# A change to a kernel

A Trainium2 kernel in Tile. Each change is traced through the code before it is run; then its result is given, and at the end why.

## The kernel

This version passes the check below.

~~~python
from contextlib import ExitStack
import concourse.bass as bass
import concourse.tile as tile
from concourse import mybir
from concourse.bass import ds, ts
from concourse.masks import make_identity
from concourse._compat import with_exitstack
FP = mybir.dt.float32
I32 = mybir.dt.int32
AF = mybir.ActivationFunctionType
ALU = mybir.AluOpType
AX = mybir.AxisListType
P = 128
TB = 512
NT = TB // P
SL = 256
NS = SL // P
EPS = 1e-5
AHEAD = 3
LAG = 2
ENG = mybir.EngineType
IN_ORDER = {ENG.PE, ENG.DVE, ENG.Activation, ENG.SP}
SYNC = mybir.DependencyInfo(mybir.DependencyClass.Sync, mybir.DependencyReason.DATA)
GROUPS = (13, 3)
@with_exitstack
def kernel_body(
    ctx: ExitStack,
    tc: tile.TileContext,
    x: bass.AP,
    decay: bass.AP,
    wqT: bass.AP,
    wvT: bass.AP,
    wgT: bass.AP,
    woT: bass.AP,
    ln_g: bass.AP,
    ln_b: bass.AP,
    gate_w: bass.AP,
    w1: bass.AP,
    b1: bass.AP,
    w2: bass.AP,
    b2: bass.AP,
    out: bass.AP,
):
    nc = tc.nc
    B, L, D = x.shape
    H = decay.shape[0]
    E, _, F = w1.shape
    NC = D // P
    NF = F // P
    NB = B * L // TB
    BPS = L // TB
    DH = D // H
    assert sum(GROUPS) == NB
    xb = x.rearrange("b (n t p) d -> (b n) p t d", t=NT, p=P)
    ob = out.rearrange("b (n t p) d -> (b n) p t d", t=NT, p=P)
    const = ctx.enter_context(tc.tile_pool(name="const", bufs=1))
    ctx.enter_context(tc.manual_schedule(engines=IN_ORDER))
    work = ctx.enter_context(tc.tile_pool(name="work", bufs=2))
    small = ctx.enter_context(tc.tile_pool(name="small", bufs=2))
    slot = ctx.enter_context(tc.tile_pool(name="slot", bufs=2))
    PACK1, PACK2 = NC * F + NF, NF * D + D
    dram = ctx.enter_context(tc.tile_pool(name="dram", bufs=1, space=bass.MemoryType.DRAM))
    ps_a = ctx.enter_context(tc.tile_pool(name="ps_a", bufs=4, space=bass.MemoryType.PSUM))
    ps_h = ctx.enter_context(tc.tile_pool(name="ps_h", bufs=3, space=bass.MemoryType.PSUM))
    ps_o = ctx.enter_context(tc.tile_pool(name="ps_o", bufs=1, space=bass.MemoryType.PSUM))
    x_tiles = {}
    def load_x(i):
        t = work.tile([P, NT, D], FP, tag="x", name=f"x_{i}", bufs=3)
        nc.sync.dma_start(out=t, in_=xb[i])
        x_tiles[i] = t
    def load_square(name, w):
        t = const.tile([P, NC, D], FP, tag=name, name=name)
        nc.scalar.dma_start(out=t, in_=w.rearrange("(c p) o -> p c o", p=P))
        return t
    load_x(0)
    lam_row = const.tile([1, H], FP, tag="lam_row", name="lam_row")
    nc.scalar.dma_start(out=lam_row, in_=decay[:, 1, :].rearrange("h x -> x h"))
    wv_sb = load_square("wv_sb", wvT)
    wg_sb = load_square("wg_sb", wgT)
    wq_sb = load_square("wq_sb", wqT)
    lng_sb = const.tile([P, NC], FP, tag="lng", name="lng_sb")
    nc.scalar.dma_start(out=lng_sb, in_=ln_g)
    lnb_sb = const.tile([P, NC], FP, tag="lnb", name="lnb_sb")
    nc.scalar.dma_start(out=lnb_sb, in_=ln_b)
    wo_sb = load_square("wo_sb", woT)
    gw_sb = const.tile([P, NC, E], FP, tag="gw", name="gw_sb")
    nc.scalar.dma_start(out=gw_sb, in_=gate_w.rearrange("(c p) e -> p c e", p=P))
    ident = const.tile([P, P], FP, tag="ident", name="ident")
    make_identity(nc, ident)
    ones = const.tile([P, P], FP, tag="ones", name="ones")
    nc.vector.memset(ones, 1.0)
    tri = const.tile([P, P], FP, tag="tri", name="tri")
    nc.gpsimd.affine_select(
        out=tri, in_=ones, compare_op=ALU.is_gt, fill=0.0, base=0,
        pattern=[[1, P]], channel_multiplier=-1,
    )
    half_neg = const.tile([P, NT, 1], FP, tag="half_neg", name="half_neg")
    nc.vector.memset(half_neg, -0.5)
    rank_sb = const.tile([P, NT, E], FP, tag="rank", name="rank_sb")
    for e in range(E):
        nc.vector.memset(rank_sb[:, :, e : e + 1], float(E - e))
    load_x(1)
    pack1 = dram.tile([E, P, PACK1], FP, tag="pack1", name="pack1")
    pack2 = dram.tile([E, P, PACK2], FP, tag="pack2", name="pack2")
    for e in range(E):
        for pack, parts in (
            (pack1, ((w1[e].rearrange("(c p) f -> p c f", p=P), NC),
                     (b1[:, ts(e, NF)].unsqueeze(1), 1))),
            (pack2, ((w2[e].rearrange("(c p) d -> p c d", p=P), NF),
                     (b2[e : e + 1].partition_broadcast(P), 1))),
        ):
            at = 0
            for src, n in parts:
                size = n * src.shape[-1]
                nc.sync.dma_start(
                    out=pack[e, :, at : at + size].rearrange("p (c f) -> p c f", c=n), in_=src
                )
                at += size
    nc.vector.tensor_scalar_mul(lng_sb, lng_sb, 0.5)
    nc.vector.tensor_scalar_mul(lnb_sb, lnb_sb, 0.5)
    lam_ch = const.tile([1, H, DH], FP, tag="lam_ch", name="lam_ch")
    nc.vector.tensor_copy(lam_ch, lam_row.unsqueeze(2).broadcast_to([1, H, DH]))
    lam_flat = lam_ch.rearrange("x h d -> x (h d)")
    lam_ps = ps_a.tile([P, TB], FP, tag="pa", name="lam_ps")
    for c in range(NC):
        nc.tensor.transpose(lam_ps[:, c : c + 1], lam_flat[:, ts(c, P)], ident[:1, :1])
    lam_col = const.tile([P, NC], FP, tag="lam_col", name="lam_col")
    nc.vector.tensor_copy(lam_col, lam_ps[:, :NC])
    lam_sb = const.tile([P, NC, TB], FP, tag="lam", name="lam_sb")
    for c in range(NC):
        nc.vector.tensor_copy(lam_sb[:, c, :], lam_col[:, c : c + 1].broadcast_to([P, TB]))
    MAXS = 4 + 14
    m_tab = const.tile([1, MAXS, E], FP, tag="m_tab", name="m_tab")
    nc.gpsimd.iota(m_tab, [[1, MAXS], [0, E]], base=0, channel_multiplier=0,
                   allow_small_or_imprecise_dtypes=True)
    e_tab = const.tile([1, MAXS, E], FP, tag="e_tab", name="e_tab")
    nc.gpsimd.iota(e_tab, [[0, MAXS], [1, E]], base=0, channel_multiplier=0,
                   allow_small_or_imprecise_dtypes=True)
    zeros = const.tile([P, 1, D], FP, tag="zeros", name="zeros")
    nc.gpsimd.memset(zeros, 0.0)
    class Group:
        def __init__(self, k, n_blocks):
            self.k, self.n_blocks = k, n_blocks
            self.cap = n_blocks * TB + SL
            self.dump = E * self.cap
            rows = self.dump + (E - 1) * SL
            self.xs = dram.tile([rows, D], FP, tag=f"xs_{k}", name=f"xs_{k}")
            self.ys = dram.tile([rows, D], FP, tag=f"ys_{k}", name=f"ys_{k}")
            self.first = const.tile([P, E], FP, tag=f"first_{k}", name=f"first_{k}")
            nc.gpsimd.iota(self.first, [[self.cap, E]], base=0, channel_multiplier=0,
                           allow_small_or_imprecise_dtypes=True)
            self.base = self.first
            self.taken = const.tile([1, E], FP, tag=f"taken_{k}", name=f"taken_{k}")
            nc.vector.memset(self.taken, 0.0)
            self.filled = []
            self.stored = []
            self.dumps = const.tile([1, MAXS, E], FP, tag=f"dumps_{k}", name=f"dumps_{k}")
            nc.vector.tensor_scalar(
                self.dumps, m_tab, float(E - 1 - MAXS), 0.0, ALU.add, ALU.max
            )
            nc.vector.tensor_scalar(
                self.dumps, self.dumps, float(SL), float(self.dump), ALU.mult, ALU.add
            )
            self.off = const.tile([1, MAXS, E], FP, tag=f"off_{k}", name=f"off_{k}")
            nc.vector.scalar_tensor_tensor(
                self.off, m_tab, float(SL), self.dumps, ALU.mult, ALU.subtract
            )
        def put(self, dma):
            key = f"xs_{self.k}"
            tc.declare_no_dep(dma.ins, group=key, reason="rows of their own")
            tc.add_to_no_dep_group(key, dma.ins)
            self.filled.append(dma.ins.name)
        def put_zeros(self, row):
            self.put(nc.gpsimd.dma_start(
                out=self.xs[ds(row, SL), :].rearrange("(t p) d -> p t d", p=P),
                in_=zeros.broadcast_to([P, NS, D]),
            ))
        def get(self, dma, writers):
            tc.add_to_no_dep_group(f"xs_{self.k}", dma.ins)
            for name in writers:
                tc.add_manual_dep(dma.ins, name, SYNC, reason="rows written before")
        def store(self, dma):
            key = f"ys_{self.k}"
            tc.declare_no_dep(
                dma.ins, group=key, keep=self.stored[-1:], reason="rows of their own"
            )
            tc.add_to_no_dep_group(key, dma.ins)
            self.stored.append(dma.ins)
    groups = [Group(k, n) for k, n in enumerate(GROUPS)]
    for m in range(E - 1):
        for gr in groups:
            gr.put_zeros(gr.dump + m * SL)
    place = {}
    for gr in groups:
        for j in range(gr.n_blocks):
            place[len(place)] = (gr, j)
    def rstd_of(var, name, eps=EPS):
        n = var.shape[1]
        r = small.tile([P, n, 1], FP, tag="rstd", name=f"rstd_{name}", bufs=4)
        nc.vector.tensor_scalar_add(r, var, eps)
        nc.gpsimd.tensor_tensor(r, r, half_neg[:, :n, :], ALU.pow)
        return r
    def row_stats(src, name):
        mv = small.tile([P, NT, 2], FP, tag="mv", name=f"mv_{name}")
        for t in range(NT):
            st = small.tile([P, 6], FP, tag="bnst", name=f"bnst_{name}_{t}", bufs=4)
            nc.vector.bn_stats(st, src(t))
            nc.vector.bn_aggr(mv[:, t, :], st)
        return mv
    def normalise(dst, src, mv, r, name):
        less = small.tile([P, 2, 1], FP, tag="less2", name=f"less_{name}")
        nc.vector.scalar_tensor_tensor(
            less, mv[:, 2:, 0:1], -1.0, r[:, 2:, :], ALU.mult, ALU.mult
        )
        for t in range(2):
            nc.vector.tensor_scalar(
                dst[:, t, :], src(t), mv[:, t, 0:1], r[:, t, :], ALU.subtract, ALU.mult
            )
        for t in range(2, NT):
            nc.scalar.activation(
                dst[:, t, :], src(t), AF.Identity, bias=less[:, t - 2, :], scale=r[:, t, :]
            )
    def columns_of(src, dst, name):
        for c in range(NC):
            pt = ps_a.tile([P, TB], FP, tag="pa", name=f"pt_{name}_{c}")
            for t in range(NT):
                nc.tensor.transpose(pt[:, ts(t, P)], src[:, t, ts(c, P)], ident)
            nc.scalar.copy(dst[:, c, :], pt)
    def project(w, xT, o, name):
        ps = ps_a.tile([P, TB], FP, tag="pa", name=name)
        for c in range(NC):
            nc.tensor.matmul(
                ps, w[:, c, ts(o, P)], xT[:, c, :], start=(c == 0), stop=(c == NC - 1)
            )
        return ps
    states = {}
    x1s, poss, wts = {}, {}, {}
    slots = []
    def attention(i):
        x_t = x_tiles.pop(i)
        xT = work.tile([P, NC, TB], FP, tag="xT", name=f"xT_{i}")
        columns_of(x_t, xT, f"x_{i}")
        yield
        state = work.tile([P, NC, TB], FP, tag="state", name=f"state_{i}")
        for o in range(NC):
            v_ps = project(wv_sb, xT, o, f"v_{i}_{o}")
            first = i % BPS == 0
            nc.vector.tensor_tensor_scan(
                state[:, o, :],
                lam_sb[:, o, :],
                v_ps,
                0.0 if first else states[i - 1][:, o, TB - 1 : TB],
                ALU.mult,
                ALU.add,
            )
        states[i] = state
        yield
        gate = work.tile([P, NC, TB], FP, tag="gate", name=f"gate_{i}")
        for o in range(NC):
            g_ps = project(wg_sb, xT, o, f"g_{i}_{o}")
            nc.scalar.activation(gate[:, o, :], g_ps, AF.Tanh, scale=0.5)
            nc.vector.scalar_tensor_tensor(
                gate[:, o, :], gate[:, o, :], 1.0, g_ps, ALU.add, ALU.mult
            )
        yield
        y = work.tile([P, NC, TB], FP, tag="y", name=f"y_{i}", bufs=1)
        for o in range(NC):
            q_ps = project(wq_sb, xT, o, f"q_{i}_{o}")
            nc.vector.tensor_tensor(y[:, o, :], q_ps, state[:, o, :], ALU.mult)
        yield
        yn = work.tile([P, NT, D], FP, tag="yn", name=f"yn_{i}", bufs=1)
        yt = []
        for t2 in range(NT // 2):
            pt = ps_a.tile([P, 2, D], FP, tag="pa", name=f"yt_{i}_{t2}")
            for u in range(2):
                for c in range(NC):
                    nc.tensor.transpose(
                        pt[:, u, ts(c, P)], y[:, c, ts(2 * t2 + u, P)], ident
                    )
            yt.append(pt)
        mv = row_stats(lambda t: yt[t // 2][:, t % 2, :], f"y{i}")
        r = rstd_of(mv[:, :, 1:2], f"y{i}")
        normalise(yn, lambda t: yt[t // 2][:, t % 2, :], mv, r, f"y{i}")
        yield
        yg = work.tile([P, NC, TB], FP, tag="yg", name=f"yg_{i}", bufs=1)
        for c in range(NC):
            pt = ps_a.tile([P, TB], FP, tag="pa", name=f"yc_{i}_{c}")
            for t in range(NT):
                nc.tensor.transpose(pt[:, ts(t, P)], yn[:, t, ts(c, P)], ident)
            nc.scalar.activation(
                yg[:, c, :], pt, AF.Identity,
                bias=lnb_sb[:, c : c + 1], scale=lng_sb[:, c : c + 1],
            )
            nc.vector.tensor_tensor(yg[:, c, :], yg[:, c, :], gate[:, c, :], ALU.mult)
        yield
        rr = work.tile([P, NT, D], FP, tag="rr", name=f"rr_{i}", bufs=1)
        for t2 in range(NT // 2):
            o_ps = ps_a.tile([P, 2, D], FP, tag="pa", name=f"ao_{i}_{t2}")
            for u in range(2):
                for c in range(NC):
                    nc.tensor.matmul(
                        o_ps[:, u, :], yg[:, c, ts(2 * t2 + u, P)], wo_sb[:, c, :],
                        start=(c == 0), stop=(c == NC - 1),
                    )
            nc.vector.tensor_tensor(
                rr[:, 2 * t2 : 2 * t2 + 2, :], o_ps, x_t[:, 2 * t2 : 2 * t2 + 2, :], ALU.add
            )
        x1 = work.tile([P, NT, D], FP, tag="x1", name=f"x1_{i}", bufs=NB)
        mv = row_stats(lambda t: rr[:, t, :], f"a{i}")
        r = rstd_of(mv[:, :, 1:2], f"a{i}")
        normalise(x1, lambda t: rr[:, t, :], mv, r, f"a{i}")
        x1s[i] = x1
        yield
        x1T = work.tile([P, NC, TB], FP, tag="x1T", name=f"x1T_{i}", bufs=1)
        columns_of(x1, x1T, f"x1_{i}")
        yield
        lg_ps = ps_a.tile([P, NT, E], FP, tag="pa", name=f"lg_{i}")
        for t in range(NT):
            for c in range(NC):
                nc.tensor.matmul(
                    lg_ps[:, t, :], x1T[:, c, ts(t, P)], gw_sb[:, c, :],
                    start=(c == 0), stop=(c == NC - 1),
                )
        def stat(name):
            return small.tile([P, NT, 1], FP, tag=name, name=f"{name}_{i}")
        def row(name):
            return small.tile([P, NT, E], FP, tag=name, name=f"{name}_{i}")
        def wide(s):
            return s.broadcast_to([P, NT, E])
        m = stat("m")
        nc.vector.tensor_reduce(m, lg_ps, AX.X, ALU.max)
        g = row("g")
        nc.vector.tensor_tensor(g, lg_ps, wide(m), ALU.subtract)
        nc.scalar.activation(g, g, AF.Exp)
        den = stat("den")
        nc.vector.tensor_reduce(den, g, AX.X, ALU.add)
        nc.vector.reciprocal(den, den)
        nc.vector.tensor_tensor(g, g, wide(den), ALU.mult)
        def largest(src, name, hot):
            top = stat(f"top{name}")
            nc.vector.tensor_reduce(top, src, AX.X, ALU.max)
            eq = row(f"eq{name}")
            nc.vector.tensor_tensor(eq, src, wide(top), ALU.is_equal)
            nc.vector.tensor_tensor(eq, eq, rank_sb, ALU.mult)
            best = stat(f"best{name}")
            nc.vector.tensor_reduce(best, eq, AX.X, ALU.max)
            nc.vector.tensor_tensor(hot, eq, wide(best), ALU.is_equal)
            return top
        hot = small.tile([P, 2, NT, E], FP, tag="hot", name=f"hot_{i}")
        top1 = largest(g, "1", hot[:, 0])
        rest = row("rest")
        nc.vector.scalar_tensor_tensor(rest, hot[:, 0], -2.0, g, ALU.mult, ALU.add)
        top2 = largest(rest, "2", hot[:, 1])
        tot = stat("tot")
        nc.vector.tensor_tensor(tot, top1, top2, ALU.add)
        nc.vector.tensor_scalar(tot, tot, 1e-8, 2.0, ALU.add, ALU.mult)
        nc.vector.reciprocal(tot, tot)
        wt = small.tile([P, 2, NT, 1], FP, tag="wt", name=f"wt_{i}", bufs=NB)
        nc.vector.tensor_tensor(wt[:, 0], top1, tot, ALU.mult)
        nc.vector.tensor_tensor(wt[:, 1], top2, tot, ALU.mult)
        wts[i] = wt
        gr, j = place[i]
        taken = row("took")
        nc.vector.tensor_tensor(taken, hot[:, 0], hot[:, 1], ALU.add)
        upto = small.tile([P, NT + 1, E], FP, tag="upto", name=f"upto_{i}")
        nc.vector.memset(upto[:, 0, :], 0.0)
        for t in range(NT):
            nc.vector.tensor_tensor(upto[:, t + 1, :], upto[:, t, :], taken[:, t, :], ALU.add)
        yield
        n_ps = ps_a.tile([P, NT + 1, E], FP, tag="pa", name=f"n_{i}")
        nc.tensor.matmul(n_ps, ones, upto, start=True, stop=False)
        nc.tensor.matmul(n_ps[:, :NT, :], tri, taken, start=False, stop=True)
        at = row("at")
        nc.vector.tensor_tensor(
            at, n_ps[:, :NT, :], gr.base.unsqueeze(1).broadcast_to([P, NT, E]), ALU.add
        )
        base = small.tile([P, E], FP, tag=f"base", name=f"base_{i}")
        nc.vector.tensor_tensor(base, n_ps[:, NT, :], gr.base, ALU.add)
        gr.base = base
        nc.vector.tensor_tensor(
            hot, hot, at.unsqueeze(1).broadcast_to([P, 2, NT, E]), ALU.mult
        )
        pos = small.tile([P, 2, NT, 1], I32, tag="pos", name=f"pos_{i}", bufs=NB)
        with nc.allow_low_precision(reason="row numbers are whole and below 2 ** 24"):
            for k in range(2):
                nc.vector.tensor_reduce(pos[:, k], hot[:, k], AX.X, ALU.add)
        poss[i] = pos
        for t in range(NT):
            for k in range(2):
                gr.put(nc.gpsimd.indirect_dma_start(
                    out=gr.xs,
                    out_offset=bass.IndirectOffsetOnAxis(ap=pos[:, k, t, :], axis=0),
                    in_=x1s[i][:, t, :],
                    in_offset=None,
                ))
        schedule(gr, j)
        yield
    def schedule(gr, j):
        last = j == gr.n_blocks - 1
        before = max(0, 4 * j - 7)
        n = 4 * gr.n_blocks + 7 - before if last else max(0, 4 * (j + 1) - 7) - before
        if n == 0:
            return
        name = f"{gr.k}_{j}"
        def vec(tag, dtype=FP):
            return small.tile([1, E], dtype, tag=f"s_{tag}", name=f"{tag}_{name}")
        def tab(tag):
            return small.tile([1, MAXS, E], FP, tag=f"s_{tag}", name=f"{tag}_{name}")[:, :n, :]
        def wide(v):
            return v.unsqueeze(1).broadcast_to([1, n, E])
        if last:
            ends = vec("ends", I32)
            nc.vector.tensor_copy(ends, gr.base[:1, :])
            for e in range(E):
                gr.put_zeros(
                    nc.values_load(
                        ends[:, e : e + 1], engines=[ENG.Pool],
                        min_val=e * gr.cap, max_val=(e + 1) * gr.cap - SL,
                    )
                )
        rows = vec("rows", I32)
        nc.vector.scalar_tensor_tensor(
            rows, gr.base[:1, :], float(SL - 1 if last else 0), gr.first[:1, :],
            ALU.add, ALU.subtract,
        )
        full = vec("full", I32)
        nc.vector.tensor_single_scalar(full, rows, SL.bit_length() - 1, ALU.logical_shift_right)
        free = vec("free")
        nc.vector.tensor_tensor(free, full, gr.taken, ALU.subtract)
        upto = vec("upto")
        nc.vector.tensor_tensor_scan(upto, ones[:1, :E], free, 0.0, ALU.mult, ALU.add)
        below = vec("below")
        nc.vector.tensor_tensor(below, upto, free, ALU.subtract)
        got = tab("got")
        nc.vector.tensor_tensor(got, wide(below), m_tab[:, :n, :], ALU.is_le)
        past = tab("past")
        nc.vector.tensor_tensor(past, wide(upto), m_tab[:, :n, :], ALU.is_le)
        nc.vector.tensor_tensor(got, got, past, ALU.subtract)
        row = vec("row")
        nc.vector.tensor_tensor(row, gr.taken, below, ALU.subtract)
        nc.vector.scalar_tensor_tensor(
            row, row, float(SL), gr.first[:1, :], ALU.mult, ALU.add
        )
        if not last:
            took = vec("take")
            nc.vector.tensor_reduce(took, got.rearrange("x m e -> x e m"), AX.X, ALU.add)
            nc.vector.tensor_tensor(gr.taken, gr.taken, took, ALU.add)
        nc.vector.tensor_tensor(past, wide(row), gr.off[:, :n, :], ALU.add)
        nc.vector.tensor_tensor(past, past, got, ALU.mult)
        at = small.tile([1, MAXS, 1], FP, tag="s_at", name=f"at_{name}")[:, :n, :]
        nc.vector.tensor_reduce(at, past, AX.X, ALU.add)
        plan = small.tile([1, 2, MAXS, 1], I32, tag="s_plan", name=f"plan_{name}", bufs=4)
        nc.vector.tensor_tensor(plan[:, 0, :n, :], at, gr.dumps[:, :n, 0:1], ALU.add)
        nc.vector.tensor_tensor(got, got, e_tab[:, :n, :], ALU.mult)
        with nc.allow_low_precision(reason="expert numbers"):
            nc.vector.tensor_reduce(plan[:, 1, :n, :], got, AX.X, ALU.add)
        for m in range(n):
            slots.append((gr, f"{name}_{m}", plan, m, gr.filled))
        gr.filled = []
    def load_slot(s):
        gr, name, plan, m, writers = s
        row = nc.values_load(
            plan[0:1, 0, m, :], engines=[ENG.SP],
            min_val=0, max_val=gr.dump + (E - 2) * SL,
        )
        e = nc.values_load(plan[0:1, 1, m, :], engines=[ENG.SP], min_val=0, max_val=E - 1)
        xg = slot.tile([P, NS, D], FP, tag="xg", name=f"xg_{name}", bufs=3)
        gr.get(
            nc.sync.dma_start(
                out=xg, in_=gr.xs[ds(row, SL), :].rearrange("(t p) d -> p t d", p=P)
            ),
            writers,
        )
        w1_t = slot.tile([P, PACK1], FP, tag="w1", name=f"w1_{name}", bufs=3)
        nc.sync.dma_start(out=w1_t, in_=pack1[ds(e, 1)].rearrange("o p n -> p (o n)"))
        return gr, name, row, xg, w1_t, e
    def load_second(name, e):
        w2_t = slot.tile([P, PACK2], FP, tag="w2", name=f"w2_{name}", bufs=3)
        nc.sync.dma_start(out=w2_t, in_=pack2[ds(e, 1)].rearrange("o p n -> p (o n)"))
        w2s[name] = w2_t
    def slot_columns(s):
        gr, name, row, xg, w1_t, e = s
        xgT = slot.tile([P, NC, SL], FP, tag="xgT", name=f"xgT_{name}")
        pt = ps_h.tile([P, NC, SL], FP, tag="ph", name=f"xt_{name}")
        for c in range(NC):
            for t in range(NS):
                nc.tensor.transpose(pt[:, c, ts(t, P)], xg[:, t, ts(c, P)], ident)
        nc.vector.tensor_copy(xgT, pt)
        return gr, name, row, xgT, w1_t
    def slot_hidden(s):
        gr, name, row, xgT, w1_t = s
        b1_t = w1_t[:, NC * F :]
        w1_t = w1_t[:, : NC * F].rearrange("p (c f) -> p c f", c=NC)
        hT = slot.tile([P, NF, SL], FP, tag="hT", name=f"hT_{name}")
        for f2 in range(NF // 2):
            ph = ps_h.tile([P, 2, SL], FP, tag="ph", name=f"ph_{name}_{f2}")
            for u in range(2):
                f = 2 * f2 + u
                for c in range(NC):
                    nc.tensor.matmul(
                        ph[:, u, :], w1_t[:, c, ts(f, P)], xgT[:, c, :],
                        start=(c == 0), stop=(c == NC - 1),
                    )
            for u in range(2):
                f = 2 * f2 + u
                nc.scalar.activation(
                    hT[:, f, :], ph[:, u, :], AF.Relu, bias=b1_t[:, f : f + 1]
                )
        return gr, name, row, hT
    def slot_out(s):
        gr, name, row, hT = s
        w2_t = w2s.pop(name)
        b2_t = w2_t[:, NF * D :].unsqueeze(1)
        w2_t = w2_t[:, : NF * D].rearrange("p (c d) -> p c d", c=NF)
        y = slot.tile([P, NS, D], FP, tag="ysl", name=f"ysl_{name}")
        po = ps_o.tile([P, NS, D], FP, tag="po", name=f"po_{name}")
        for t in range(NS):
            for f in range(NF):
                nc.tensor.matmul(
                    po[:, t, :], hT[:, f, ts(t, P)], w2_t[:, f, :],
                    start=(f == 0), stop=(f == NF - 1),
                )
        nc.vector.tensor_tensor(y, po, b2_t.broadcast_to([P, NS, D]), ALU.add)
        return gr, row, y
    def store_slot(s):
        gr, row, y = s
        gr.store(nc.sync.dma_start(
            out=gr.ys[ds(row, SL), :].rearrange("(t p) d -> p t d", p=P), in_=y
        ))
        left[gr.k] -= 1
        if left[gr.k] == 0:
            to_gather.extend((i, t) for i in place if place[i][0] is gr for t in range(NT))
    def gather(i, t):
        gr, _ = place[i]
        both = []
        for k in range(2):
            yk = work.tile([P, D], FP, tag=f"y{k}", name=f"y{k}_{i}_{t}", bufs=AHEAD + 2)
            dma = nc.gpsimd.indirect_dma_start(
                out=yk.bitcast(I32),
                out_offset=None,
                in_=gr.ys.bitcast(I32),
                in_offset=bass.IndirectOffsetOnAxis(ap=poss[i][:, k, t, :], axis=0),
            )
            for ins in gr.stored:
                tc.add_manual_dep(dma.ins, ins.name, SYNC, reason="rows stored before")
            both.append(yk)
        return i, t, both
    def weigh(i, t, both):
        x1, wt = x1s[i], wts[i]
        for k, yk in enumerate(both):
            nc.vector.scalar_tensor_tensor(
                x1[:, t, :], yk, wt[:, k, t, :], x1[:, t, :], ALU.mult, ALU.add
            )
        if t == 0:
            stats[i] = small.tile([P, NT, 2], FP, tag="mvf", name=f"mvf_{i}")
        st = small.tile([P, 6], FP, tag="bnst", name=f"bnst_f{i}_{t}", bufs=4)
        nc.vector.bn_stats(st, x1[:, t, :])
        nc.vector.bn_aggr(stats[i][:, t, :], st)
        if t == NT - 1:
            to_scale.append(i)
    def scale_of(i):
        scales[i] = rstd_of(stats[i][:, :, 1:2], f"f{i}", EPS / 4)
        to_end.append(i)
    def end(i):
        x1, r = x1s[i], scales[i]
        less = small.tile([P, NT, 1], FP, tag="less", name=f"less_{i}")
        nc.vector.scalar_tensor_tensor(less, stats[i][:, :, 0:1], -1.0, r, ALU.mult, ALU.mult)
        for t in range(NT):
            nc.scalar.activation(
                x1[:, t, :], x1[:, t, :], AF.Identity,
                bias=less[:, t, :], scale=r[:, t, :],
            )
        nc.scalar.dma_start(out=ob[i], in_=x1)
    loaded, turned, hidden, out_of = [], [], [], []
    seconds, w2s = [], {}
    to_gather, gathered, to_scale, to_end = [], [], [], []
    stats, scales = {}, {}
    left = {gr.k: 4 * gr.n_blocks + 7 for gr in groups}
    turn = [0]
    debt = [0.0]
    def load_ahead():
        while slots and len(loaded) + len(turned) < 3:
            s = load_slot(slots.pop(0))
            loaded.append(s)
            seconds.append((s[1], s[-1]))
        while seconds and len(w2s) < 3:
            load_second(*seconds.pop(0))
    def turn_ahead():
        if loaded and not turned:
            turned.append(slot_columns(loaded.pop(0)))
    def combining():
        return to_gather or gathered or to_scale or to_end
    def some_combining(n):
        for _ in range(n):
            if to_end:
                end(to_end.pop(0))
            if to_scale:
                scale_of(to_scale.pop(0))
            if to_gather:
                gathered.append(gather(*to_gather.pop(0)))
            if len(gathered) > AHEAD or (gathered and not to_gather):
                weigh(*gathered.pop(0))
    def half():
        turn[0] ^= 1
        done = False
        if turn[0] or not hidden:
            load_ahead()
            turn_ahead()
            if turned:
                hidden.append(slot_hidden(turned.pop(0)))
                done = True
        if not done and (len(hidden) == 2 or (hidden and not turned and not slots)):
            out_of.append(slot_out(hidden.pop(0)))
            done = True
        elif out_of:
            store_slot(out_of.pop(0))
        load_ahead()
        turn_ahead()
        debt[0] += len(to_gather) / max(1, 2 * sum(left.values()) - 8)
        some_combining(int(debt[0]))
        debt[0] -= int(debt[0])
        return done
    steps = {i: attention(i) for i in range(NB)}
    next(steps[0])
    for i in range(NB + 1):
        if 0 < i < NB - 1:
            load_x(i + 1)
        now = max(0, min(10, 2 * (len(slots) + len(loaded) + len(turned) - LAG)))
        def fill(n):
            nonlocal now
            for _ in range(n):
                if now and half():
                    now -= 1
        old = steps[i - 1] if i else iter(())
        new = steps[i] if i < NB else iter(())
        after = steps[i + 1] if i + 1 < NB else iter(())
        next(old, None)
        next(new, None)
        fill(1)
        next(old, None)
        next(new, None)
        next(old, None)
        fill(1)
        next(new, None)
        fill(1)
        next(old, None)
        fill(1)
        next(old, None)
        next(after, None)
        fill(3)
        next(old, None)
        fill(now)
    while half() or out_of:
        pass
    while combining():
        some_combining(1)
def kernel(**inputs):
    import numpy as _np
    import concourse.bacc as _bacc
    import concourse.tile as _tile
    from concourse import mybir as _mybir
    from concourse.bass_utils import run_bass_kernel_spmd as _run
    a = {name[3:]: _np.asarray(v) for name, v in inputs.items()}
    def columns(v):
        return v.reshape(-1, P).T
    laid = {
        "x": a["attn_x"],
        "decay": a["attn_decay"],
        "wqT": a["attn_Wq"].T,
        "wvT": a["attn_Wv"].T,
        "wgT": a["attn_Wg"].T,
        "woT": a["attn_Wo"].T,
        "ln_g": columns(a["attn_ln_g"]),
        "ln_b": columns(a["attn_ln_b"]),
        "gate_w": a["ffn_gate_W"],
        "w1": a["ffn_W1"],
        "b1": columns(a["ffn_b1"]),
        "w2": a["ffn_W2"],
        "b2": a["ffn_b2"],
    }
    nc = _bacc.Bacc("TRN2", target_bir_lowering=False, num_devices=1)
    arrays, args = {}, []
    for name, v in laid.items():
        v = _np.ascontiguousarray(v)
        arrays[f"in_{name}_dram"] = v
        args.append(nc.dram_tensor(f"in_{name}_dram", v.shape, _mybir.dt.from_np(v.dtype), kind="ExternalInput").ap())
    args.append(nc.dram_tensor("out_0_dram", laid["x"].shape, _mybir.dt.float32, kind="ExternalOutput").ap())
    with _tile.TileContext(nc) as tc:
        kernel_body(tc, *args)
    r = _run(nc, [arrays], core_ids=[0])
    return r.results[0]["out_0_dram"]
~~~

## The check

Each version is built for the chip and then run in the instruction-level simulator with its race detector on. The run must end, and the outputs must be finite and agree with the reference within bounds. A version can fail by a data race, a semaphore race, a deadlock, NaN or inf, wrong values, a read of memory that it has not written, or a refusal by the build. The simulator fills memory that was never written with NaN and refuses most reads of bytes that still belong to an earlier tile. Tile gives a tile its slot at its first write; tiles of one tag take their slots in the order in which the code first writes them, while other ready work may be reordered; a deadlock over slots is found when the kernel is built.

## Change 1, to the kernel above

~~~diff
--- before.py
+++ after.py
@@ -60,9 +60,10 @@
     slot = ctx.enter_context(tc.tile_pool(name="slot", bufs=2))
     PACK1, PACK2 = NC * F + NF, NF * D + D
     dram = ctx.enter_context(tc.tile_pool(name="dram", bufs=1, space=bass.MemoryType.DRAM))
-    ps_a = ctx.enter_context(tc.tile_pool(name="ps_a", bufs=4, space=bass.MemoryType.PSUM))
-    ps_h = ctx.enter_context(tc.tile_pool(name="ps_h", bufs=3, space=bass.MemoryType.PSUM))
-    ps_o = ctx.enter_context(tc.tile_pool(name="ps_o", bufs=1, space=bass.MemoryType.PSUM))
+    ps_a = ctx.enter_context(tc.tile_pool(name="ps_a", bufs=3, space=bass.MemoryType.PSUM))
+    ps_y = ctx.enter_context(tc.tile_pool(name="ps_y", bufs=2, space=bass.MemoryType.PSUM))
+    ps_s = ctx.enter_context(tc.tile_pool(name="ps_s", bufs=3, space=bass.MemoryType.PSUM))
+    lam_sb = const.tile([P, NC, TB], FP, tag="lam", name="lam_sb")
     x_tiles = {}
     def load_x(i):
         t = work.tile([P, NT, D], FP, tag="x", name=f"x_{i}", bufs=3)
@@ -100,9 +101,10 @@
     for e in range(E):
         nc.vector.memset(rank_sb[:, :, e : e + 1], float(E - e))
     load_x(1)
+    load_x(2)
     pack1 = dram.tile([E, P, PACK1], FP, tag="pack1", name="pack1")
     pack2 = dram.tile([E, P, PACK2], FP, tag="pack2", name="pack2")
-    for e in range(E):
+    def put_side_by_side(e, after):
         for pack, parts in (
             (pack1, ((w1[e].rearrange("(c p) f -> p c f", p=P), NC),
                      (b1[:, ts(e, NF)].unsqueeze(1), 1))),
@@ -112,23 +114,15 @@
             at = 0
             for src, n in parts:
                 size = n * src.shape[-1]
-                nc.sync.dma_start(
+                dma = nc.sync.dma_start(
                     out=pack[e, :, at : at + size].rearrange("p (c f) -> p c f", c=n), in_=src
                 )
                 at += size
+                if after is not None:
+                    tc.add_manual_dep(dma.ins, after, SYNC, reason="not all at once")
+                    after = None
     nc.vector.tensor_scalar_mul(lng_sb, lng_sb, 0.5)
     nc.vector.tensor_scalar_mul(lnb_sb, lnb_sb, 0.5)
-    lam_ch = const.tile([1, H, DH], FP, tag="lam_ch", name="lam_ch")
-    nc.vector.tensor_copy(lam_ch, lam_row.unsqueeze(2).broadcast_to([1, H, DH]))
-    lam_flat = lam_ch.rearrange("x h d -> x (h d)")
-    lam_ps = ps_a.tile([P, TB], FP, tag="pa", name="lam_ps")
-    for c in range(NC):
-        nc.tensor.transpose(lam_ps[:, c : c + 1], lam_flat[:, ts(c, P)], ident[:1, :1])
-    lam_col = const.tile([P, NC], FP, tag="lam_col", name="lam_col")
-    nc.vector.tensor_copy(lam_col, lam_ps[:, :NC])
-    lam_sb = const.tile([P, NC, TB], FP, tag="lam", name="lam_sb")
-    for c in range(NC):
-        nc.vector.tensor_copy(lam_sb[:, c, :], lam_col[:, c : c + 1].broadcast_to([P, TB]))
     MAXS = 4 + 14
     m_tab = const.tile([1, MAXS, E], FP, tag="m_tab", name="m_tab")
     nc.gpsimd.iota(m_tab, [[1, MAXS], [0, E]], base=0, channel_multiplier=0,
@@ -229,10 +223,12 @@
     def project(w, xT, o, name):
         ps = ps_a.tile([P, TB], FP, tag="pa", name=name)
         for c in range(NC):
-            nc.tensor.matmul(
+            last = nc.tensor.matmul(
                 ps, w[:, c, ts(o, P)], xT[:, c, :], start=(c == 0), stop=(c == NC - 1)
             )
+        projected[0] = last.ins.name
         return ps
+    projected = [None]
     states = {}
     x1s, poss, wts = {}, {}, {}
     slots = []
@@ -271,7 +267,7 @@
         yn = work.tile([P, NT, D], FP, tag="yn", name=f"yn_{i}", bufs=1)
         yt = []
         for t2 in range(NT // 2):
-            pt = ps_a.tile([P, 2, D], FP, tag="pa", name=f"yt_{i}_{t2}")
+            pt = ps_y.tile([P, 2, D], FP, tag="py", name=f"yt_{i}_{t2}")
             for u in range(2):
                 for c in range(NC):
                     nc.tensor.transpose(
@@ -280,6 +276,7 @@
             yt.append(pt)
         mv = row_stats(lambda t: yt[t // 2][:, t % 2, :], f"y{i}")
         r = rstd_of(mv[:, :, 1:2], f"y{i}")
+        yield
         normalise(yn, lambda t: yt[t // 2][:, t % 2, :], mv, r, f"y{i}")
         yield
         yg = work.tile([P, NC, TB], FP, tag="yg", name=f"yg_{i}", bufs=1)
@@ -481,7 +478,7 @@
     def slot_columns(s):
         gr, name, row, xg, w1_t, e = s
         xgT = slot.tile([P, NC, SL], FP, tag="xgT", name=f"xgT_{name}")
-        pt = ps_h.tile([P, NC, SL], FP, tag="ph", name=f"xt_{name}")
+        pt = ps_s.tile([P, NC, SL], FP, tag="ps", name=f"xt_{name}")
         for c in range(NC):
             for t in range(NS):
                 nc.tensor.transpose(pt[:, c, ts(t, P)], xg[:, t, ts(c, P)], ident)
@@ -493,7 +490,7 @@
         w1_t = w1_t[:, : NC * F].rearrange("p (c f) -> p c f", c=NC)
         hT = slot.tile([P, NF, SL], FP, tag="hT", name=f"hT_{name}")
         for f2 in range(NF // 2):
-            ph = ps_h.tile([P, 2, SL], FP, tag="ph", name=f"ph_{name}_{f2}")
+            ph = ps_s.tile([P, 2, SL], FP, tag="ps", name=f"ph_{name}_{f2}")
             for u in range(2):
                 f = 2 * f2 + u
                 for c in range(NC):
@@ -513,7 +510,7 @@
         b2_t = w2_t[:, NF * D :].unsqueeze(1)
         w2_t = w2_t[:, : NF * D].rearrange("p (c d) -> p c d", c=NF)
         y = slot.tile([P, NS, D], FP, tag="ysl", name=f"ysl_{name}")
-        po = ps_o.tile([P, NS, D], FP, tag="po", name=f"po_{name}")
+        po = ps_s.tile([P, NS, D], FP, tag="ps", name=f"po_{name}")
         for t in range(NS):
             for f in range(NF):
                 nc.tensor.matmul(
@@ -622,33 +619,46 @@
         return done
     steps = {i: attention(i) for i in range(NB)}
     next(steps[0])
-    for i in range(NB + 1):
-        if 0 < i < NB - 1:
-            load_x(i + 1)
+    lam_ch = const.tile([1, H, DH], FP, tag="lam_ch", name="lam_ch")
+    nc.vector.tensor_copy(lam_ch, lam_row.unsqueeze(2).broadcast_to([1, H, DH]))
+    lam_flat = lam_ch.rearrange("x h d -> x (h d)")
+    lam_ps = ps_a.tile([P, TB], FP, tag="pa", name="lam_ps")
+    for c in range(NC):
+        nc.tensor.transpose(lam_ps[:, c : c + 1], lam_flat[:, ts(c, P)], ident[:1, :1])
+    lam_col = const.tile([P, NC], FP, tag="lam_col", name="lam_col")
+    nc.vector.tensor_copy(lam_col, lam_ps[:, :NC])
+    for c in range(NC):
+        nc.vector.tensor_copy(lam_sb[:, c, :], lam_col[:, c : c + 1].broadcast_to([P, TB]))
+    to_pack = list(range(E))
+    for i in range(NB + 2):
         now = max(0, min(10, 2 * (len(slots) + len(loaded) + len(turned) - LAG)))
         def fill(n):
             nonlocal now
+            if to_pack:
+                put_side_by_side(to_pack.pop(0), projected[0])
             for _ in range(n):
                 if now and half():
                     now -= 1
-        old = steps[i - 1] if i else iter(())
-        new = steps[i] if i < NB else iter(())
-        after = steps[i + 1] if i + 1 < NB else iter(())
-        next(old, None)
-        next(new, None)
-        fill(1)
+        older, old, new, after = (
+            steps[j] if 0 <= j < NB else iter(()) for j in (i - 2, i - 1, i, i + 1)
+        )
         next(old, None)
         next(new, None)
         next(old, None)
         fill(1)
+        next(older, None)
+        next(new, None)
+        next(old, None)
+        next(older, None)
+        fill(1)
         next(new, None)
         fill(1)
         next(old, None)
-        fill(1)
-        next(old, None)
+        if 0 < i < NB - 2:
+            load_x(i + 2)
         next(after, None)
-        fill(3)
-        next(old, None)
+        fill(2)
+        next(older, None)
         fill(now)
     while half() or out_of:
         pass
~~~

### Trace

1. The hunks, in order.
   - PSUM pools: `ps_a` 4 to 3, `ps_y` new with 2, `ps_s` new with 3; `ps_h` and `ps_o` go. `lam_sb` is declared early.
   - `load_x(2)` is added to the prologue.
   - The packing loop becomes `put_side_by_side(e, after)`, with a manual dependency on its first DMA.
   - The lambda block moves behind `next(steps[0])`.
   - `project` records `last.ins.name` in `projected[0]`.
   - `yt` moves to tag `py`, and a `yield` is put before `normalise(yn, ...)`.
   - `xt`, `ph` and `po` share tag `ps`.
   - The main loop runs over `range(NB + 2)` with `older`, new step positions, packing inside `fill`, and `load_x(i + 2)`.

2. PSUM space: 3 + 2 + 3 = 8 tiles. `[P, 2, D]` shares the old `pa` slot with `[P, TB]`; with D = 256 each is 2 × 256 × 4 = 2048 bytes, one bank. `[P, NC, SL]` and `[P, 2, SL]` are 2048 bytes too. The Trainium skill's PSUM page gives eight 2 KiB banks per partition, so exactly eight are used. SBUF gains no tile and no buffer.

3. Generator steps. After the change `attention` yields 11 times: s1 columns, s2 scan, s3 gate, s4 y, s5 yt and stats, s6 normalise, s7 yg, s8 rr and x1, s9 x1T, s10 routing, s11 scatter and `schedule`. Does each block receive 11 calls? One trip calls `old` 4 times, `new` 3, `after` 1 and `older` 3, so a block gets 1 + 3 + 4 + 3 = 11. Block 0 gets s1 from `next(steps[0])`, s2 to s4 at i = 0, s5 to s8 at i = 1, s9 to s11 at i = 2. Block 15 gets s1 at i = 14, s2 to s4 at 15, s5 to s8 at 16, s9 to s11 at 17, the last value of `range(18)`. Out-of-range indices give `iter(())`. No step is lost.

4. `x`, 3 buffers. The prologue loads 0, 1 and 2. At i = 1 `load_x(3)` follows s8 of block 0, whose `rr` addition is the last read of x_0; s1 of block 3 comes at i = 2. A middle trip, i = 7: s8 of block 6 is emitted, then `load_x(9)` takes x_6's slot. The last is i = 13: `load_x(15)`, used at i = 14. Every load waits only on instructions earlier in the code, so the in-order SP queue cannot block on a later one.

5. Tiles that live across steps, in the order of one trip: s5(old), s2(new), s6(old), s9(older), s3(new), s7(old), s10(older), s4(new), s8(old), s1(after), s11(older).
   - `y`, one buffer: read in s5(old), rewritten in s4(new), later in the same trip.
   - `gate`, two: gate_{i} is written in s3 while gate_{i-1} still awaits s7; gate_{i-2} was consumed the trip before.
   - `xT`, two: its last read is s4(new), before s1(after). `state`, two: state_{i-2} was last read by s2 and s4 of the previous trip.
   - `yn`, `yg`, `rr`, `x1T`, one each: s6 to s7, s7 to s8, within s8, s9 to s10; each is consumed before the next trip's write.
   - `hot`, `took`, `upto`: s10 to s11, two buffers, one per trip.

6. The new `yield` leaves `mv`, `r` and both `py` tiles live across s2(new) only. That step allocates none of those tags, and no `fill` stands between s5 and s6. `py` has two buffers; the next two come in the following trip after s6. This closes.

7. `pa` with three buffers: does any step hold a tile beyond itself? `columns_of` and `project` use one tile at a time, each with its reader directly behind it. s8 uses two, each read by its own addition. `lg_ps` is read out in s10, `n_ps` in s11 before `schedule`. Every slot's readers are therefore in the code before the third following write. In `ps`, `xt` is copied at once, each `ph` is read by its two Relu calls, and `po` by its addition. No cycle over banks arises, and live tiles never share a bank.

8. Lambda. `lam_sb` is read first in s2 of block 0, at i = 0. Its four-stage chain (`lam_ch`, transposes, `lam_col`, copies) is emitted before the loop. `lam_ps` columns 0 to NC-1 are written and only `lam_ps[:, :NC]` is read. The name exists before any generator reaches it.

9. Packing. Could a slot read an unwritten pack? The constants `4 * gr.n_blocks + 7` and `E - 1` dump steps imply E = 8. `fill` is called five times per trip and packs one expert each even when `now` is 0: experts 0 to 4 at i = 0, 5 to 7 at i = 1. `projected[0]` is already set, as s2 of block 0 precedes the first `fill`. The awaited matmul depends on x_0 or x_1 and the weights, loaded earlier. Slots first exist after `schedule` for j = 1, at i = 3, so all pack writes precede every `pack1[ds(e, 1)]` read and remain tracked.

10. Plans, four buffers. `schedule` gives n = 0, 1, 4, 4 and so on, then 18 for j = 12. At i = 4 `now` is 0 and the total becomes 5; at i = 5 `now` is 6, consuming 3 and adding 4, giving 6; at i = 6 `now` is 8, and the total stays 6. Pending slots span at most three plans. After j = 12 at i = 14 the total is 20, then 15, 11, and at i = 17 24. Plan 1_2 needs the slot of plan 0_10, whose slots were loaded long before. No write waits on a later load.

11. Stop condition and combining. With `LAG` 2 the slots never run dry inside the loop, so `hidden` alternates 1 and 2 and `while half() or out_of` starts in a phase that returns True. At i = 17 some group 0 slots are still unfinished, so `to_gather` fills only after the loop. Could a `rstd` tile of `scale_of` then be caught behind attention's four-buffer rotation before `end` reads it? No attention step remains at that point.

12. Scatter order. `gr.filled` is still collected before `schedule`, and `get` adds those names for each slot; the SP order of slots is unchanged. `gather` still depends on every entry of `gr.stored`.

13. Weighing: no fault was found. The riskiest new access is `load_x(i + 2)` over the x_{i-1} slot; it is closed by the `next(old, None)` just before it, which emits s8 with the final read of that tile. Next is the tighter PSUM split, closed by each reader standing within its own step or in s6 of the same trip. The forecast is a pass, with small doubt left for the manual dependency on a PE instruction.

Verdict before the run: it passes the check (chance of passing: 90 in 100).

### Result

The version passed the check.

## Why change 1 passed

A near version deadlocked:

~~~text
DeadlockException: Deadlock detected!
Tile x_7_1135 (needed by I-1136, InstDMACopy from kernel.py::70) is waiting for a slot of tag 'x' of pool 'work' (bufs=3); all of that tag's slots are held by x_4_393, x_5_621, x_6_878.
If the tiles on a line above must be live at the same time, raise bufs= for their tag or give some of them another tag.
  line 698, in kernel: with _tile.TileContext(nc) as tc:
~~~

From that version to this one:

~~~diff
--- before.py
+++ after.py
@@ -632,6 +632,4 @@
     to_pack = list(range(E))
     for i in range(NB + 2):
-        if 0 < i < NB - 2:
-            load_x(i + 2)
         now = max(0, min(10, 2 * (len(slots) + len(loaded) + len(turned) - LAG)))
         def fill(n):
@@ -657,4 +655,6 @@
         fill(1)
         next(old, None)
+        if 0 < i < NB - 2:
+            load_x(i + 2)
         next(after, None)
         fill(2)
~~~

The easiest place to break is `load_x(i + 2)`. SP and PE are both in `IN_ORDER`, and tag `x` has three buffers, so x_{i+2} needs the slot of x_{i-1}. The last read of x_{i-1} is the `rr` addition in the eighth step of block i-1. The passing version emits the load just after the `next(old, None)` that traces this step, so the SP queue waits only on earlier code.

The near version issued the load at the head of the trip. At i = 5 that is x_7, and x_4 is still held until the eighth step of block 4. This is also the first trip with `now` above 0 (five slots, so 6), so `fill` puts slot loads behind x_7 on SP. `slot_columns` then puts PE transposes that need those loads ahead of block 4's output matmuls. The `rr` addition needs those matmuls, and the circle closes.

The message names x_7 waiting on x_4, x_5 and x_6, which fits. It does not print the PE leg, so that leg is likely, read from the code. Trips 1 to 4 have `now` at 0 and escape. The deciding rule comes from the code's in-order queues and the message's slot wait.

On a chip. No chip run of this version is shown, and a pass in the simulator leaves that open.

The trace in hindsight. Step 4 decided it: each x load follows the last read of the slot it takes.

Two details are false.
- Step 10, "consuming 3 and adding 4, giving 6; at i = 6 `now` is 8": the second `half()` at i = 5 returns False without using `now`. Seven calls consume 4 slots and leave 5, so `now` at i = 6 is 6. The total reaches 6 after i = 6, and the later 20, 15, 11 and 24 stand.
- Step 5, "last read by s2 and s4 of the previous trip": s4 reads state_{i-2} in trip i-2; only s2 reads it in trip i-1.

Step 2's D = 256 rests on a shape not printed. The pass settles the doubt over the manual dependency on a PE instruction.

To carry over. When a prefetch moves within an in-order software pipeline, check that the last read of the slot it reuses is emitted before it, and whether loads queued behind it feed PE work that stands before that read.
